# A change to a kernel

A Trainium2 kernel in raw Bass. Each change is traced through the code before it is run; then its result is given, and at the end why.

## The inputs

The reference program's inputs, by name, type and shape:

~~~text
dense_ctx: float32 [2048, 16]
ids: int32 [2048, 40]
tbl_0: float32 [125000, 64]
tbl_1: float32 [1000, 64]
tbl_2: float32 [12500, 64]
tbl_3: float32 [1000, 64]
tbl_4: float32 [125000, 64]
tbl_5: float32 [1250, 64]
tbl_6: float32 [125000, 64]
tbl_7: float32 [1250, 64]
tbl_8: float32 [1000, 64]
tbl_9: float32 [1000, 64]
tbl_10: float32 [1000, 64]
tbl_11: float32 [1000, 64]
tbl_12: float32 [1000, 64]
tbl_13: float32 [1000, 64]
tbl_14: float32 [1000, 64]
tbl_15: float32 [1250, 64]
tbl_16: float32 [1250, 64]
tbl_17: float32 [12500, 64]
tbl_18: float32 [1000, 64]
tbl_19: float32 [1000, 64]
tbl_20: float32 [1250, 64]
tbl_21: float32 [1000, 64]
tbl_22: float32 [1000, 64]
tbl_23: float32 [1250, 64]
tbl_24: float32 [12500, 64]
tbl_25: float32 [12500, 64]
tbl_26: float32 [12500, 64]
tbl_27: float32 [1250, 64]
tbl_28: float32 [1000, 64]
tbl_29: float32 [1000, 64]
tbl_30: float32 [12500, 64]
tbl_31: float32 [1250, 64]
tbl_32: float32 [12500, 64]
tbl_33: float32 [1250, 64]
tbl_34: float32 [1250, 64]
tbl_35: float32 [1250, 64]
tbl_36: float32 [1250, 64]
tbl_37: float32 [1250, 64]
tbl_38: float32 [1250, 64]
tbl_39: float32 [1250, 64]
W_top1: float32 [796, 512]
b_top1: float32 [512]
W_top2: float32 [512, 256]
b_top2: float32 [256]
W_top3: float32 [256, 1]
L0_rec_W: float32 [780, 64, 64]
~~~

## The kernel

This version passes the check below. Parts that the changes do not touch are left out, as marked.

~~~python
import concourse.bass as bass
from concourse import mybir
from contextlib import ExitStack
import itertools
BATCH, FIELDS, DIM = 2048, 40, 64
PAIRS = FIELDS * (FIELDS - 1) // 2
DENSE, H1, H2 = 16, 512, 256
P = 128
CB = 512
# ... lines 10 to 112 stand in the diff
def parts(c):
    return range(PARTS) if c == 0 else range(1)
def samples(c, q):
    width = CB // len(parts(c))
    return slice(q * width, (q + 1) * width)
def blocks_of(c, q):
    count = SUB // len(parts(c))
    return range(q * count, (q + 1) * count)
def part_of(c, n):
    return n * len(parts(c)) // N
# ... lines 123 to 146 stand in the diff
    out, count = [], [0] * GROUPS
# ... lines 148 to 154 stand in the diff
        out.append(sums)
    assert max(count) <= P
    return out
# ... lines 158 to 162 left out
def make_batches():
    out = []
    for c in range(CHUNKS):
        width = len(parts(c))
        batches = []
        for q in parts(c):
            for g in range(GROUPS):
                end = Z_FIRST[g + 1] if g < LAST_GROUP else N_COLUMNS
# ... lines 171 to 174 left out
BATCHES = make_batches()
SUMS_BEFORE = [sum(len(BATCHES[x]) for x in range(c)) for c in range(CHUNKS)]
def last_product(c, j):
    q, _, columns = BATCHES[c][j]
    return (q * N_COLUMNS + columns[-1]) // len(parts(c))
# ... lines 180 to 185 left out
for c in range(CHUNKS):
    for j, (q, g, _) in enumerate(BATCHES[c]):
        Z_GROUPS[c, g, q] = j
# ... lines 189 to 198 stand in the diff
        for n, s in enumerate(STEPS[c]):
            for t in tiles_used(s):
                needs.setdefault((c, part_of(c, n), t // 2), n)
# ... lines 202 to 206 left out
        for n, step in enumerate(STEPS[c]):
# ... lines 208 to 210 left out
EMB_LAST = make_emb_last()
def emb_at(c, t):
    return (c * TSTEPS + t // 2) % EMB_RING * 2 + t % 2
# ... lines 214 to 226 stand in the diff
    if c == 0 and q == 0:
        return 0
    i, j = f // 4, f % 4
    here = NEEDS[c, q, i]
    before = NEEDS[c, q, i - 1] if i else here - 4
    in_time = c * N + before + j * (here - before) / 4 - 14
    steady = SECOND_CHUNK + FIELD_STEPS * ((c - 1) * FIELDS + f) if c else FIRST_PART + FIELD_STEPS / PARTS * f
    return max(1, int(min(in_time, steady)))
# ... lines 235 to 250 left out
GATHERS, RING_USE, GATHERED = make_gathers()
RING_ORDER = list(RING_USE)
def make_order():
# ... lines 254 to 268 left out
    reduces, turns = [], []
    def add_sum():
        at, j = sums.pop(0)
        out.append(("sum", at, j))
        q, g, _ = BATCHES[at][j]
# ... lines 274 to 276 left out
    for c in range(CHUNKS):
        for n in range(N):
            while transposes and transposes[0][0] <= c * N + n:
# ... lines 280 to 292 stand in the diff
                at, j = add_sum()
                if j == len(BATCHES[at]) - 1:
# ... lines 295 to 317 stand in the diff
    ACT = mybir.ActivationFunctionType
    ctx = ExitStack()
    with ctx:
        def sb(name, shape, dt=f32):
# ... lines 322 to 336 stand in the diff
        ysb = h1[0:1, 0, :]
        w12s = sb("w12s", [P, 2, ZG, P])
        w3s = sb("w3s", [P, M2])
        b1s = sb("b1s", [P, M1])
        b2s = sb("b2s", [P, M2])
        ident = sb("ident", [P, P])
        band = sb("band", [P, 2 * TILE - 1])
        u = ctx.enter_context(nc.psum_tensor("u", [P, UBUF, 2, CB], f32))
        zacc = ctx.enter_context(nc.psum_tensor("zacc", [P, 2, CB], f32))
        index_loaded = sem("index_loaded")
        rest_loaded = sem("rest_loaded")
        small_loaded = sem("small_loaded")
        w12_loaded = [sem(f"w12_loaded{i}") for i in (0, 1)]
# ... lines 350 to 362 stand in the diff
        sums_done = sem("sums_done")
        z_copied = sem("z_copied")
        top_ready = sem("top_ready")
        top_copied = sem("top_copied")
        out_stored = sem("out_stored")
        block = ctx.enter_context(nc.Block())
        def z_blocks(c, q, count=1):
            first = q + (ZG * (c % 2) if q < ZTWO else 0)
            return z[:, first:first + count, :]
        @block.sync
# ... lines 373 to 386 stand in the diff
            pool.wait_ge(ident_made, 1)
# ... lines 388 to 419 stand in the diff
            act.dma_start(b1s[:, :], b1).then_inc(small_loaded, 16)
            act.dma_start(b2s[:, :], b2).then_inc(small_loaded, 16)
            def load_w12(b):
                if b % (M1 + M2) < M1:
                    act.dma_start(w12s[:, b % 2, :, :], w1[:, b % (M1 + M2), :, :]).then_inc(w12_loaded[b % 2], 16)
# ... lines 425 to 428 left out
            load_w12(1)
            def copy_emb(c, i, q, o):
                act.wait_ge(rows_transposed, TURN_OF[c, i, q] + 1)
# ... lines 432 to 437 stand in the diff
                act.wait_ge(sums_done, SUMS_BEFORE[c] + Z_GROUPS[c, g, q] + 1)
                free_z(c, 2 * g)
                at = samples(c, q)
                nc.scalar.activation(z_blocks(c, 2 * g, 2)[:, :, at], zacc[:, :, at], ACT.Copy).then_inc(z_copied, 1)
# ... lines 442 to 444 left out
            def free_z(c, q):
                if c and q >= ZTWO:
                    act.wait_ge(top_ready, (c - 1) * TOP_GROUPS +
                                (TOP_GROUPS if H2_BLOCK <= q < H2_BLOCK + M2 else M1))
            def copy_turned(c, x, o):
                act.wait_ge(rows_turned, 2 * c + x + 1)
                first = ROW_BLOCK + 2 * x
# ... lines 452 to 454 left out
                else:
                    ins = nc.scalar.activation(z[0:DENSE_ROW, first, :], u[0:DENSE_ROW, BUFFER[o], 0, :], ACT.Copy)
                ins.then_inc(z_copied, 1)
# ... lines 458 to 472 stand in the diff
                acc = u[:, BUFFER[o], 0, :]
                act.wait_ge(top_ready, c * TOP_GROUPS + group + 1)
                if layer == 1:
# ... lines 476 to 487 left out
                if layer == 3:
                    act.wait_ge(top_copied, (c + 1) * TOP_GROUPS)
                    act.dma_start(y[:, c * CB:(c + 1) * CB], ysb).then_inc(out_stored, 16)
# ... lines 491 to 501 left out
            act.wait_ge(out_stored, CHUNKS * 16)
        @block.vector
        def _(dve):
# ... lines 505 to 531 stand in the diff
                if c or m >= PRING:
# ... lines 533 to 570 stand in the diff
                    multiply(o[1], o[2], o)
                elif o[0] == "reduce" and o[1] * N + o[2] in ON_VECTOR:
                    reduce_row(o[1], o[2])
        @block.tensor
        def _(pe):
            def buffer_free(o):
                last = BEFORE[o]
                if last is None:
                    return
                if last[0] == "pairs":
                    pe.wait_ge(prod_ready, last[1] * N + last[2] + 1)
                elif last[0] == "transpose":
                    pe.wait_ge(emb_ready, TURN_OF[last[1:]] + 1)
                elif last[0] == "turn":
                    pe.wait_ge(z_copied, Z_COPY[last[1], ROW_BLOCK + 2 * last[2], 0])
                else:
                    pe.wait_ge(top_copied, last[1] * TOP_GROUPS + last[2] + 1)
            def transpose_step(c, i, q, b):
                for h in (0, 1):
                    t = 2 * i + h
                    if t < FT:
                        pe.wait_ge(first_gathered[t], GATHERED[c, q, t] * 16)
                    else:
                        ring = RING_USE[c, q, t] % GRING
                        pe.wait_ge(rows_gathered[ring], GATHERED[c, q, t] * 16)
                    for s in blocks_of(c, q):
                        x = first_fields[:, c % 2, s, t * P:(t + 1) * P] if t < FT else gathered[:, ring, s, :]
                        last = nc.tensor.transpose(u[:, b, h, s * P:(s + 1) * P], x, ident[:, :])
                last.then_inc(rows_transposed, 1)
            seen = set()
# ... lines 601 to 630 stand in the diff
                pe.wait_ge(prod_ready, c * N + COLUMNS[c][last_product(c, j)] + 1)
                before = Z_ORDER.index((c, g, q)) - 1
                if before >= 0 and (j == 0 or BATCHES[c][j - 1][:2] != (q, g)):
                    pe.wait_ge(z_copied, Z_COPY[Z_ORDER[before]])
                for m in columns:
                    x, i = divmod(q * N_COLUMNS + m, len(parts(c)))
                    for h, e, bank, cg, r in PLACES[m]:
                        half = slice(e * DIM, (e + 1) * DIM)
                        last = nc.tensor.matmul(zacc[TILE * cg:TILE * cg + TILE, bank, samples(c, q)],
                                                band[half, TILE - 1 - r:2 * TILE - 1 - r],
                                                prod[half, (c * N_COLUMNS + x) % PRING, h, samples(c, i)],
                                                start=(r == 0), stop=Z_LAST[g, bank, cg] == (m, h, e))
                last.then_inc(sums_done, 1)
# ... lines 644 to 655 stand in the diff
                acc = u[:, b, 0, :]
                if layer == 2 and m == 0:
                    pe.wait_ge(top_copied, c * TOP_GROUPS + M1)
                elif layer == 3:
                    pe.wait_ge(small_loaded, 3 * 16)
                    pe.wait_ge(top_copied, c * TOP_GROUPS + M1 + M2)
# ... lines 662 to 664 left out
                for q in range(count):
                    if layer == 1:
                        if m == 0:
                            pe.wait_ge(z_copied, Z_COPY[(c, ROW_BLOCK + (q - ROW_BLOCK) // 2 * 2, 0) if q >= ROW_BLOCK
# ... lines 669 to 671 left out
                        rows = LASTK if q == LAST_BLOCK else P
                        last = nc.tensor.matmul(acc, w12s[0:rows, m % 2, q, :], z_blocks(c, q)[0:rows, 0, :],
                                                start=(q == 0), stop=(q == count - 1))
                    elif layer == 2:
                        last = nc.tensor.matmul(acc, w12s[:, (M1 + m) % 2, q, :], h1[:, q, :],
                                                start=(q == 0), stop=(q == count - 1))
                    else:
                        last = nc.tensor.matmul(acc[0:1, :], w3s[:, q:q + 1], h2[:, q, :],
                                                start=(q == 0), stop=(q == count - 1))
# ... lines 681 to 686 stand in the diff
                if o[0] == "pairs":
                    pair_step(o[1], o[2], BUFFER[o])
                elif o[0] == "transpose":
# ... lines 690 to 694 left out
                elif o[0] == "top":
                    top_group(o[1], o[2], BUFFER[o])
def z_rows():
    out = []
# ... lines 699 to 712 stand in the diff
    import numpy as np
    import concourse.bacc as bacc
    from concourse.bass_utils import run_bass_kernel_spmd
    nc = bacc.Bacc("TRN2", target_bir_lowering=False, num_devices=1)
    arrays = {}
    def given(name, a):
        a = np.ascontiguousarray(a)
        arrays[name] = a
        return nc.dram_tensor(name, a.shape, mybir.dt.from_np(a.dtype), kind="ExternalInput").ap()
    ids = np.asarray(inputs["ids"])
# ... lines 723 to 746 stand in the diff
        w1[row] = top1[p]
    w1[LAST_BLOCK * P + DENSE_ROW:LAST_BLOCK * P + LASTK] = top1[PAIRS:]
    w1 = given("w_top1", w1.reshape(ZG, P, M1, P).transpose(1, 2, 0, 3))
    w2 = given("w_top2", np.asarray(inputs["W_top2"]).reshape(M1, P, M2, P).transpose(1, 2, 0, 3))
    w3 = given("w_top3", np.asarray(inputs["W_top3"]).reshape(M2, P).T)
    b1 = given("b_top1", np.asarray(inputs["b_top1"]).reshape(M1, P).T)
# ... lines 753 to 758 stand in the diff
~~~

## The check

Each version is built for the chip and then run in the instruction-level simulator with its race detector on. The run must end, and the outputs must be finite and agree with the reference within bounds. A version can fail by a data race, a semaphore race, a deadlock, NaN or inf, wrong values, a read of memory that it has not written, or a refusal by the build. The simulator fills memory that was never written with NaN and refuses most reads of bytes that still belong to an earlier tile.

## Change 1, to the kernel above

~~~diff
--- before.py
+++ after.py
@@ -10,103 +10,143 @@
 CHUNKS = BATCH // CB
 SUB = CB // P
 T = FIELDS // 2
-FT = 8
-FF = 8
-RT = FF // 2
-ROWS_FROM = (4, 13)
-ROW_EVERY = 1.0
+FT = 4
+FF = 2 * FT
+ROW_REST = 4
 ROW_RING = 3
 REDUCE_LAG = 3
-VECTOR_EVERY = 3
+VECTOR_RING = 2
+VECTOR_EVERY = 5
+VECTOR_SPACE = 8
+POOL_RING = 2
+POOL_EVERY = 5
+LEVELS = (32, 16, 8, 4, 2, 1)
 TILE = 32
 TILES = P // TILE
 SUMB = 2
-PRING = 7
+PRING = 6
 LAG = 4
 UBUF = 3
 GRING = 4
-SLOT = 5
+SLOT = 4
 WRING = 7
+PIECE_RING = 3
+HUB = FT
+SWAP = T
+EARLY = 9
+EARLY_EVERY = 2
 ZTWO = 2
-EMB_RING = 12
+EMB_RING = 14
 TSTEPS = T // 2
 M1, M2 = H1 // P, H2 // P
 TOP_GROUPS = M1 + M2 + 1
 TOP_EVERY = 6
 TRANSPOSE_LEAD = 2
 LANDING = 9
-FIELD_STEPS = 3.8
+FIELD_STEPS = 4.2
 FIRST_PART = 48
-SECOND_CHUNK = 140
+SECOND_CHUNK = 130
 def pair(i, j):
     return i * FIELDS - i * (i + 1) // 2 + (j - i - 1)
-def make_steps():
-    columns, present = [], {}
-    for t in range(T):
-        present[t] = len(columns)
-        columns += [("col", k, t) for k in range(RT * sum(t >= first for first in ROWS_FROM), t)]
+def field(t, half):
+    return 2 * HUB + 1 - half if t == SWAP else 2 * t + half
+def make_columns():
+    columns = []
+    for t in range(HUB + 1, T):
+        new = [("col", k, t) for k in range(HUB + 1, t)]
         if t % 4 == 3:
-            columns += [("half", t - 3), ("half", t - 1)]
-    rows = [("row", t, s, a) for t in range(T) for a in (0, 1) if t >= ROWS_FROM[a] for s in range(SUB)]
-    steps, units, n_units = [], [], 0
-    row_units = {}
-    next_row = 0
+            first = len(columns) % 2
+            s = t - 3
+            own = s == HUB
+            halves = [("half", s, s + 1 if own else HUB, HUB), ("half", s + 2, SWAP, SWAP)]
+            low = [(s + 1, s + own), (s + 2, s + 1 + 2 * own), (s + 3, s + 3)][own:]
+            low = [(s + 2, s + 1), (s + 3, s + 3)] if own else [(s + 1, s), (s + 2, s + 1), (s + 3, s + 3)]
+            high = [(s + 1, s + 2), (s + 2, s + 3)] if own else [(s, s), (s + 1, s + 2), (s + 2, s + 3)]
+            hubs = [("hub",) + x + y for x, y in zip(low, high)]
+            new = new[:first] + halves + hubs + new[first:]
+        columns += new
+    return columns
+def banks_of(step):
+    return (step[1], step[1] + 1) if step[0] == "half" else (HUB, HUB) if step[0] == "hub" else (step[2], step[2])
+def moving(step, h, e):
+    if step[0] == "half":
+        return step[1] + h if h != e else step[2 + h]
+    return step[1 + 2 * h + e] if step[0] == "hub" else step[1]
+def fields_of(step, h, e):
+    return field(moving(step, h, e), h), field(banks_of(step)[h], e)
+RUNS = {0: (((6, 0, 5), (4, 5, 6), (6, 6, 8)), ((7, 0, 6), (5, 6, 8))),
+        1: (((4, 0, 4), (2, 4, 5), (0, 5, 6), (2, 6, 8)), ((5, 0, 4), (3, 4, 6), (1, 6, 8)))}
+AGAINST = {0: range(FF), 1: [f % FT for f in range(FF)]}
+ROW_TILES = list(range(FT, T)) + [0, 1]
+def runs_of(t):
+    return RUNS[t] if t in RUNS else tuple(((2 * t + h, 0, FF),) for h in (0, 1))
+def row_pairs(t):
+    out, seen = [], set()
+    for runs in runs_of(t):
+        for at, first, last in runs:
+            for f in AGAINST.get(t, range(FF))[first:last]:
+                new = f != at and (at, f) not in seen and (f, at) not in seen and (t not in RUNS or f < at or f == at + 1)
+                seen.add((at, f))
+                out.append((at, f) if new else None)
+    return out
+def tiles_used(step):
+    if step[0] == "two":
+        return tiles_used(step[1]) + tiles_used(step[2])
+    if step[0] == "row":
+        return sorted({at // 2 for runs in runs_of(step[1]) for at, _, _ in runs})
+    tiles = {*banks_of(step), *(moving(step, h, e) for h in (0, 1) for e in (0, 1))}
+    return sorted({HUB if t == SWAP else t for t in tiles})
+COLUMN_STEPS = make_columns()
+ROW_STEPS = [("row", t, s) for t in [1, 0] + ROW_TILES[:-2] for s in range(SUB)]
+N_COLUMNS = len(COLUMN_STEPS)
+PARTS = 2
+def make_whole():
+    steps, rows = [], list(ROW_STEPS)
+    every = (N_COLUMNS - ROW_REST) / len(rows)
+    for m, step in enumerate(COLUMN_STEPS):
+        while rows and m >= (len(ROW_STEPS) - len(rows)) * every:
+            assert max(tiles_used(rows[0])) <= max(max(tiles_used(x)) for x in COLUMN_STEPS[:m + 1])
+            steps.append(rows.pop(0))
+        steps.append(step)
+    assert not rows
+    return steps
+def make_first():
+    steps = []
+    for q in range(PARTS):
+        twos = [("two", *COLUMN_STEPS[m:m + 2], q) for m in range(0, N_COLUMNS, 2)]
+        rows = [("row", x[1], q * SUB // PARTS + x[2] // PARTS) for x in ROW_STEPS if x[2] % PARTS == 0]
+        mixed = []
+        if q == 0:
+            for i in range(EARLY // 2 + 1):
+                now = [x for x in rows if max(tiles_used(x)) // 2 <= i]
+                ready = [x for x in twos if max(tiles_used(x)) // 2 <= i]
+                rows, twos = rows[len(now):], twos[len(ready):]
+                mixed += spread(ready, now)
+        steps += mixed + spread(twos, rows)
+    return steps
+def spread(columns, rows):
+    every = (len(columns) + 1) / (len(rows) + 1)
+    out = []
     for m in range(len(columns) + 1):
-        while rows and (m == len(columns) or
-                        m >= max(present[rows[0][1]], next_row)):
-            step = rows.pop(0)
-            next_row = max(m, next_row) + ROW_EVERY
-            piece = step[1], step[3]
-            if piece not in row_units:
-                n_units += -n_units % (WRING * SLOT) if n_units % (WRING * SLOT) > WRING * SLOT - RT else 0
-                row_units[piece] = n_units
-                n_units += RT
-            steps.append(step)
-            units.append([row_units[piece]])
-        if m < len(columns):
-            steps.append(columns[m])
-            units.append([n_units])
-            n_units += 1
-    n_units += -n_units % SLOT
-    return columns, steps, units, n_units
-COLUMN_STEPS, WHOLE, WHOLE_UNITS, N_UNITS = make_steps()
-WSLOTS = N_UNITS // SLOT
-assert WSLOTS * SLOT == N_UNITS
-def make_first():
-    steps, units = [], []
-    for q in range(PARTS):
-        held = None
-        for step, unit in zip(WHOLE, WHOLE_UNITS):
-            if step[0] == "row":
-                if step[2] % PARTS == 0:
-                    steps.append(("row", step[1], q * SUB // PARTS + step[2] // PARTS, step[3]))
-                    units.append(unit)
-            elif held is None:
-                held = step, unit
-            else:
-                steps.append(("two", held[0], step, q))
-                units.append(held[1] + unit)
-                held = None
-        assert held is None
-    return steps, units
-PARTS = 2
-FIRST, FIRST_UNITS = make_first()
+        count = len(rows) if m == len(columns) else min(len(rows), int((m + 1) / every))
+        out += rows[sum(x[0] == "row" for x in out):count]
+        out += columns[m:m + 1]
+    return out
+WHOLE = make_whole()
+FIRST = make_first()
 N = len(WHOLE)
 assert len(FIRST) == N
 STEPS = [FIRST] + [WHOLE] * (CHUNKS - 1)
-UNITS = [FIRST_UNITS] + [WHOLE_UNITS] * (CHUNKS - 1)
 COLUMNS = [[n for n, s in enumerate(steps) if s[0] != "row"] for steps in STEPS]
 ROWS = [[n for n, s in enumerate(steps) if s[0] == "row"] for steps in STEPS]
-N_COLUMNS = len(COLUMN_STEPS)
-assert all(len(x) == N_COLUMNS for x in COLUMNS)
+assert all(len(x) == N_COLUMNS // (PARTS if c == 0 else 1) * (PARTS if c == 0 else 1) for c, x in enumerate(COLUMNS))
 GROUPS = 2
 LAST_GROUP = GROUPS - 1
 ROW_BLOCK = 2 * GROUPS
-ROW_PIECES = [(t, a) for a in (0, 1) for t in range(ROWS_FROM[a], T)]
-ROW_BLOCKS = -(-len(ROW_PIECES) * 2 * FF // P)
+ROW_BLOCKS = -(-len(ROW_TILES) * 2 * FF // P)
 ZG = ROW_BLOCK + ROW_BLOCKS
 LAST_BLOCK = ZG - 1
-DENSE_ROW = len(ROW_PIECES) * 2 * FF - (ROW_BLOCKS - 1) * P
+DENSE_ROW = len(ROW_TILES) * 2 * FF - (ROW_BLOCKS - 1) * P
 LASTK = DENSE_ROW + DENSE
 assert LASTK <= P
 H2_BLOCK = 2
@@ -123,24 +163,33 @@
 def stream(c, q):
     return q if c == 0 else PARTS - 1 + c
 STREAMS = stream(CHUNKS - 1, 0) + 1
-def slots_of(c, n):
-    width = RT if STEPS[c][n][0] == "row" else 1
-    return sorted({x // SLOT for u in UNITS[c][n] for x in (u, u + width - 1)})
-for n in ROWS[-1]:
-    assert WHOLE_UNITS[n][0] // (WRING * SLOT) == (WHOLE_UNITS[n][0] + RT - 1) // (WRING * SLOT)
-SLOT_DONE = {}
-for c in range(CHUNKS):
-    for n in range(N):
-        for s in slots_of(c, n):
-            SLOT_DONE[stream(c, part_of(c, n)), s] = c * N + n
-def w_load(p, s):
-    return p * -(-(WSLOTS - s % WRING) // WRING) + s // WRING + 1
-def w_before(p, s):
-    return (p, s - WRING) if s >= WRING else (p - 1, max(x for x in range(WSLOTS) if x % WRING == s))
-def units_of(step):
-    return (((0, 1), (1, 0)),) if step[0] == "half" else (((0, 0), (0, 1)), ((1, 0), (1, 1)))
-Z_FIRST = (0, max(m for m in range(0, N_COLUMNS, SUMB * PARTS)
-                  if sum(len(units_of(s)) for s in COLUMN_STEPS[:m]) <= P))
+WSLOTS = N_COLUMNS // SLOT
+assert WSLOTS * SLOT == N_COLUMNS
+def column_of(c, n):
+    return len(parts(c)) * COLUMNS[c].index(n) % N_COLUMNS
+def slot_of(c, n):
+    return stream(c, part_of(c, n)) * WSLOTS + column_of(c, n) // SLOT
+def make_pieces():
+    out = []
+    for c in range(CHUNKS):
+        for n in ROWS[c]:
+            x = stream(c, part_of(c, n)), STEPS[c][n][1]
+            if x not in out:
+                out.append(x)
+    return out
+PIECES = make_pieces()
+PIECE = {x: i for i, x in enumerate(PIECES)}
+def piece_of(c, n):
+    return PIECE[stream(c, part_of(c, n)), STEPS[c][n][1]]
+SLOT_DONE = {slot_of(c, n): c * N + n for c in range(CHUNKS) for n in COLUMNS[c]}
+PIECE_DONE = {piece_of(c, n): c * N + n for c in range(CHUNKS) for n in ROWS[c]}
+def make_loads():
+    out = [(SLOT_DONE.get(x - WRING, -1), 2 * x / WRING, "slot", x) for x in range(STREAMS * WSLOTS)]
+    out += [(PIECE_DONE.get(x - PIECE_RING, -1), 2 * x / PIECE_RING - 1, "piece", x) for x in range(len(PIECES))]
+    return [x[2:] for x in sorted(out)]
+LOADS = make_loads()
+Z_FIRST = (0, P // 2)
+assert Z_FIRST[1] % (SUMB * PARTS) == 0
 def group_at(m):
     return max(g for g in range(GROUPS) if Z_FIRST[g] <= m)
 def make_places():
@@ -148,7 +197,7 @@
     for m, step in enumerate(COLUMN_STEPS):
         g = group_at(m)
         sums = []
-        for halves in units_of(step):
+        for halves in (((0, 0), (0, 1)), ((1, 0), (1, 1))):
             k = count[g]
             count[g] += 1
             sums += [(h, e, e, k % TILES, k // TILES) for h, e in halves]
@@ -189,10 +238,6 @@
 Z_ORDER = list(Z_GROUPS)
 TOPS = [(1, m, ZG) for m in range(M1)] + [(2, m, M1) for m in range(M2)] + [(3, 0, M2)]
 assert len(TOPS) == TOP_GROUPS
-def tiles_used(step):
-    if step[0] == "two":
-        return tiles_used(step[1]) + tiles_used(step[2])
-    return [step[1], step[2]] if step[0] == "col" else [step[1]] if step[0] == "row" else [step[1], step[1] + 1]
 def make_needs():
     needs = {}
     for c in range(CHUNKS):
@@ -214,13 +259,26 @@
 def emb_before(c, i):
     x = c * TSTEPS + i - EMB_RING
     return EMB_LAST[divmod(x, TSTEPS)] if x >= 0 else None
+def last_batch_step(c, j):
+    return c * N + COLUMNS[c][last_product(c, j)] + LAG
+def make_top_steps():
+    out = []
+    for c in range(1, CHUNKS):
+        batches = [j for j in range(len(BATCHES[c])) if j % TOP_EVERY == 0]
+        out += [last_batch_step(c, j) for j in batches[:TOP_GROUPS]]
+    return out
+TOP_STEPS = make_top_steps()
 def make_reducers():
-    on_scalar, on_vector = [], []
-    for c in range(CHUNKS):
-        for r, n in enumerate(ROWS[c]):
-            (on_vector if r % VECTOR_EVERY == VECTOR_EVERY - 1 else on_scalar).append(c * N + n)
-    return on_scalar, on_vector
-ON_SCALAR, ON_VECTOR = make_reducers()
+    rows = [c * N + n for c in range(CHUNKS) for n in ROWS[c]]
+    early = [x for x in rows if x < N // PARTS and max(tiles_used(FIRST[x])) <= EARLY]
+    on_vector = set(early[EARLY_EVERY - 1::EARLY_EVERY])
+    on_vector.update([x for x in rows if x < N and x not in early][VECTOR_EVERY - 1::VECTOR_EVERY])
+    for at in TOP_STEPS:
+        on_vector.update([x for x in rows if x <= at and x // N == at // N][-VECTOR_RING:])
+    others = [x for x in rows if x >= N and x not in on_vector]
+    on_pool = set(others[POOL_EVERY - 1::POOL_EVERY])
+    return [x for x in rows if x not in on_vector and x not in on_pool], sorted(on_vector), sorted(on_pool)
+ON_SCALAR, ON_VECTOR, ON_POOL = make_reducers()
 def reduced_in(c, which):
     return sum(x < (c + 1) * N for x in which)
 def issue_step(c, q, f):
@@ -280,13 +338,15 @@
                 out.append(("transpose",) + transposes.pop(0)[1:])
             out.append(("pairs", c, n))
             if n in ROWS[c]:
-                reduces.append((c * N + n + REDUCE_LAG, c, n))
+                at = c * N + n
+                visits = [x for x in TOP_STEPS if at <= x < at + VECTOR_SPACE and x // N == c]
+                reduces.append((min(visits) if at in ON_VECTOR and visits else at + REDUCE_LAG, c, n))
+                reduces.sort()
             while reduces and reduces[0][0] <= c * N + n:
                 _, at, r = reduces.pop(0)
                 out.append(("reduce", at, r))
-                if r == ROWS[at][-1]:
-                    turns.append((c * N + n + LAG, at, 0))
-                    turns.append((c * N + n + LAG, at, 1))
+                if c * N + n >= at * N + ROWS[at][-1] and not any(x[1] == at for x in reduces):
+                    turns += [(c * N + n + LAG, at, x) for x in (0, 1)]
             while turns and turns[0][0] <= c * N + n:
                 out.append(("turn",) + turns.pop(0)[1:])
             while sums and sums[0][0] * N + COLUMNS[sums[0][0]][last_product(*sums[0])] + LAG <= c * N + n:
@@ -295,23 +355,28 @@
                     tops = [("top", at, group) for group in range(TOP_GROUPS)]
                 elif tops and j % TOP_EVERY == 0:
                     out.append(tops.pop(0))
-    for _, at, r in reduces:
-        out.append(("reduce", at, r))
-        if r == ROWS[at][-1]:
-            turns += [(0, at, 0), (0, at, 1)]
-    for turn in turns:
-        out.append(("turn",) + turn[1:])
+    out += [("reduce", at, r) for _, at, r in reduces]
     while sums:
         add_sum()
+    if reduces:
+        turns += [(0, CHUNKS - 1, x) for x in (0, 1)]
+    out += [("turn",) + turn[1:] for turn in turns]
     out += [("top", CHUNKS - 1, group) for group in range(TOP_GROUPS)]
     return out
 ORDER = make_order()
+def make_pool_order():
+    out = [(issue_step(c, q, 2 * t + e), "gather", c, q, t, e) for c, q, t in GATHERS for e in (0, 1)]
+    for x in ON_POOL:
+        place = max([i for i, o in enumerate(out) if o[0] <= x + 1], default=-1) + 1
+        out.insert(place, (x + 1, "reduce", x))
+    return [o[1:] for o in out]
+POOL_ORDER = make_pool_order()
 USES = [o for o in ORDER if o[0] in ("pairs", "transpose", "turn", "top")]
 BUFFER = {o: i % UBUF for i, o in enumerate(USES)}
 BEFORE = {o: USES[i - UBUF] if i >= UBUF else None for i, o in enumerate(USES)}
 Z_COPIES = [o[1:] if o[0] == "copy z" else (o[1], ROW_BLOCK + 2 * o[2], 0) for o in ORDER if o[0] in ("copy z", "turn")]
 Z_COPY = {x: i + 1 for i, x in enumerate(Z_COPIES)}
-def pair_tower(nc, ids, tables, w_pairs, dense, w1, b1, w2, b2, w3, y):
+def pair_tower(nc, ids, tables, w_pairs, w_rows, dense, w1, b1, w2, b2, w3, y):
     f32 = mybir.dt.float32
     i32, u32 = mybir.dt.int32, mybir.dt.uint32
     ALU = mybir.AluOpType
@@ -322,15 +387,18 @@
             return ctx.enter_context(nc.sbuf_tensor(name, shape, dt))
         def sem(name):
             return ctx.enter_context(nc.semaphore(name))
-        weights = sb("weights", [P, WRING * SLOT * P])
+        weights = sb("weights", [P, WRING, SLOT, P])
+        row_weights = sb("row_weights", [P, PIECE_RING, FF * DIM])
         index = sb("index", [P, CHUNKS * SUB * FIELDS], i32)
-        first_fields = sb("first_fields", [P, 2, SUB, FT * P])
+        first_fields = sb("first_fields", [P, 2, SUB, FF * DIM])
         gathered = sb("gathered", [P, GRING, SUB, P])
         emb = sb("emb", [P, 2 * EMB_RING, CB])
+        emb_swap = sb("emb_swap", [P, 2, CB])
         prod = sb("prod", [P, PRING, 2, CB])
         row_prod = sb("row_prod", [P, ROW_RING, 2, FF * DIM])
-        row_prod_v = sb("row_prod_v", [P, 2, FF * DIM])
-        row_sums = sb("row_sums", [P, SUB, ROW_BLOCKS * P])
+        row_prod_p = sb("row_prod_p", [P, POOL_RING, 2, FF * DIM])
+        row_prod_v = sb("row_prod_v", [P, VECTOR_RING, 2, FF * DIM])
+        row_sums = sb("row_sums", [P, 2, SUB, ROW_BLOCKS * P])
         z = sb("z", [P, ZG + ZTWO, CB])
         h1 = sb("h1", [P, M1, CB])
         h2 = z[:, H2_BLOCK:H2_BLOCK + M2, :]
@@ -350,13 +418,17 @@
         dense_loaded = sem("dense_loaded")
         ident_made = sem("ident_made")
         band_made = sem("band_made")
+        sums_cleared = sem("sums_cleared")
         w_loaded = [sem(f"w_loaded{i}") for i in range(WRING)]
+        piece_loaded = [sem(f"piece_loaded{i}") for i in range(PIECE_RING)]
         first_gathered = [sem(f"first_gathered{t}") for t in range(FT)]
         rows_gathered = [sem(f"rows_gathered{i}") for i in range(GRING)]
         rows_transposed = sem("rows_transposed")
         emb_ready = sem("emb_ready")
         rows_reduced = sem("rows_reduced")
         rows_reduced_v = sem("rows_reduced_v")
+        rows_reduced_p = sem("rows_reduced_p")
+        halved = sem("halved")
         rows_turned = sem("rows_turned")
         u_ready = sem("u_ready")
         prod_ready = sem("prod_ready")
@@ -373,14 +445,18 @@
         def _(sp):
             first = len(blocks_of(0, 0)) * FIELDS
             sp.dma_start(index[:, 0:first], ids[:, 0:first]).then_inc(index_loaded, 16)
-            for p in range(STREAMS):
-                for s in range(WSLOTS):
-                    if p == 0 and s == WRING:
-                        sp.dma_start(index[:, first:], ids[:, first:]).then_inc(rest_loaded, 16)
-                    if p or s >= WRING:
-                        sp.wait_ge(u_ready, SLOT_DONE[w_before(p, s)] + 1)
-                    at = s % WRING * SLOT * P
-                    sp.dma_start(weights[:, at:at + SLOT * P], w_pairs[s, :, :]).then_inc(w_loaded[s % WRING], 16)
+            for i, (kind, x) in enumerate(LOADS):
+                if i == WRING + PIECE_RING:
+                    sp.dma_start(index[:, first:], ids[:, first:]).then_inc(rest_loaded, 16)
+                if kind == "slot":
+                    if x >= WRING:
+                        sp.wait_ge(u_ready, SLOT_DONE[x - WRING] + 1)
+                    sp.dma_start(weights[:, x % WRING, :, :], w_pairs[x % WSLOTS, :, :, :]).then_inc(w_loaded[x % WRING], 16)
+                else:
+                    if x >= PIECE_RING:
+                        sp.wait_ge(u_ready, PIECE_DONE[x - PIECE_RING] + 1)
+                    sp.dma_start(row_weights[:, x % PIECE_RING, :], w_rows[ROW_TILES.index(PIECES[x][1]), :, :]
+                                 ).then_inc(piece_loaded[x % PIECE_RING], 16)
         @block.gpsimd
         def _(pool):
             pool.memset(ident[:, :], 0.0).then_inc(ident_made, 1)
@@ -388,32 +464,52 @@
             pool.affine_select(out=ident[:, :], in_=ident[:, :], compare_op=ALU.not_equal, fill=1.0, base=0,
                                pattern=[[-1, P]], channel_multiplier=1).then_inc(ident_made, 1)
             pool.wait_ge(index_loaded, 16)
-            for c, q, t in GATHERS:
-                if (c, q, t) == (0, 1, 0):
+            def gather(c, q, t, e):
+                if (c, q, t, e) == (0, 1, 0, 0):
                     pool.wait_ge(rest_loaded, 16)
-                if t < FT:
+                if e == 0 and t < FT:
                     if c >= 2 and t == 0:
                         pool.wait_ge(prod_ready, (c - 2) * N + ROWS[c - 2][-1] + 1)
                     if c >= 2:
                         pool.wait_ge(rows_transposed, TURN_OF[c - 2, t // 2, len(parts(c - 2)) - 1] + 1)
-                elif RING_USE[c, q, t] >= GRING:
+                elif e == 0 and RING_USE[c, q, t] >= GRING:
                     at, part, tile = RING_ORDER[RING_USE[c, q, t] - GRING]
                     pool.wait_ge(rows_transposed, TURN_OF[at, tile // 2, part] + 1)
-                for e in (0, 1):
-                    if issue_step(c, q, 2 * t + e):
-                        pool.wait_ge(prod_ready, issue_step(c, q, 2 * t + e))
-                    for s in blocks_of(c, q):
-                        col = (c * SUB + s) * FIELDS + 2 * t + e
-                        if t < FT:
-                            to = first_fields[:, c % 2, s, t * P + e * DIM:t * P + (e + 1) * DIM]
-                            done = first_gathered[t]
-                        else:
-                            to = gathered[:, RING_USE[c, q, t] % GRING, s, e * DIM:(e + 1) * DIM]
-                            done = rows_gathered[RING_USE[c, q, t] % GRING]
-                        pool.indirect_dma_start(
-                            out=to, out_offset=None, in_=tables[2 * t + e],
-                            in_offset=bass.IndirectOffsetOnAxis(ap=index[:, col:col + 1].bitcast(u32), axis=0),
-                        ).then_inc(done, 16)
+                if issue_step(c, q, 2 * t + e):
+                    pool.wait_ge(prod_ready, issue_step(c, q, 2 * t + e))
+                for s in blocks_of(c, q):
+                    col = (c * SUB + s) * FIELDS + 2 * t + e
+                    if t < FT:
+                        to = first_fields[:, c % 2, s, t * P + e * DIM:t * P + (e + 1) * DIM]
+                        done = first_gathered[t]
+                    else:
+                        to = gathered[:, RING_USE[c, q, t] % GRING, s, e * DIM:(e + 1) * DIM]
+                        done = rows_gathered[RING_USE[c, q, t] % GRING]
+                    pool.indirect_dma_start(
+                        out=to, out_offset=None, in_=tables[2 * t + e],
+                        in_offset=bass.IndirectOffsetOnAxis(ap=index[:, col:col + 1].bitcast(u32), axis=0),
+                    ).then_inc(done, 16)
+            def reduce_row(at):
+                c, n = divmod(at, N)
+                r = ON_POOL.index(at)
+                pool.wait_ge(prod_ready, at + 1)
+                if c >= 2 and at == min(x for x in ON_POOL if x >= c * N):
+                    pool.wait_ge(rows_turned, 2 * (c - 1))
+                _, t, s = STEPS[c][n]
+                q = 2 * ROW_TILES.index(t) * FF
+                x = row_prod_p[:, r % POOL_RING, :, :].rearrange("p h (f d) -> p (h f) d", d=DIM)
+                for i, width in enumerate(LEVELS):
+                    if i:
+                        pool.wait_ge(halved, r * (len(LEVELS) - 1) + i)
+                    last = i == len(LEVELS) - 1
+                    to = row_sums[:, c % 2, s, q:q + 2 * FF].unsqueeze(2) if last else x[:, :, 0:width]
+                    nc.gpsimd.tensor_tensor(to, x[:, :, 0:width], x[:, :, width:2 * width], ALU.add
+                                            ).then_inc(rows_reduced_p if last else halved, 1)
+            for o in POOL_ORDER:
+                if o[0] == "gather":
+                    gather(*o[1:])
+                else:
+                    reduce_row(o[1])
         @block.scalar
         def _(act):
             act.dma_start(w3s[:, :], w3).then_inc(small_loaded, 16)
@@ -432,6 +528,12 @@
                 if emb_before(c, i) is not None:
                     act.wait_ge(prod_ready, emb_before(c, i) + 1)
                 at = samples(c, q)
+                if i == HUB // 2:
+                    if c >= 2:
+                        act.wait_ge(prod_ready, (c - 1) * N)
+                    for h in (0, 1):
+                        to, of = slice((1 - h) * DIM, (2 - h) * DIM), slice(h * DIM, (h + 1) * DIM)
+                        nc.scalar.activation(emb_swap[to, c % 2, at], u[of, BUFFER[o], HUB % 2, at], ACT.Copy)
                 first = emb_at(c, 2 * i)
                 nc.scalar.activation(emb[:, first:first + 2, at], u[:, BUFFER[o], :, at], ACT.Copy).then_inc(emb_ready, 1)
             def copy_z(c, g, q):
@@ -458,15 +560,15 @@
             def reduce_rows(c, n):
                 act.wait_ge(prod_ready, c * N + n + 1)
                 r = ON_SCALAR.index(c * N + n)
-                if c and n == ROWS[c][0]:
-                    act.wait_ge(rows_turned, 2 * c)
-                _, t, s, a = STEPS[c][n]
+                if c >= 2 and c * N + n == min(x for x in ON_SCALAR if x >= c * N):
+                    act.wait_ge(rows_turned, 2 * (c - 1))
+                _, t, s = STEPS[c][n]
                 slot = r % ROW_RING
                 for h in (0, 1):
                     for f in range(FF):
-                        q = (2 * ROW_PIECES.index((t, a)) + h) * FF + f
+                        q = (2 * ROW_TILES.index(t) + h) * FF + f
                         x = row_prod[:, slot, h, f * DIM:(f + 1) * DIM]
-                        last = nc.scalar.activation(x, x, ACT.Copy, accum_out=row_sums[:, s, q:q + 1])
+                        last = nc.scalar.activation(x, x, ACT.Copy, accum_out=row_sums[:, c % 2, s, q:q + 1])
                 last.then_inc(rows_reduced, 1)
             def copy_top(c, group, o):
                 layer, m, _ = TOPS[group]
@@ -505,27 +607,39 @@
             dve.memset(band[:, :], 0.0).then_inc(band_made, 1)
             dve.wait_ge(band_made, 1)
             dve.memset(band[:, TILE - 1:TILE], 1.0).then_inc(band_made, 1)
+            dve.memset(row_sums[:, :, :, ROW_BLOCKS * P - P + DENSE_ROW:], 0.0).then_inc(sums_cleared, 1)
             def multiply(c, n, o):
                 step = STEPS[c][n]
                 products = u[:, BUFFER[o], :, :]
                 q = part_of(c, n)
                 dve.wait_ge(u_ready, c * N + n + 1)
                 if step[0] == "row":
-                    _, _, s, a = step
-                    x = first_fields[:, c % 2, s:s + 1, a * FF * DIM:(a + 1) * FF * DIM].broadcast_to([P, 2, FF * DIM])
+                    _, t, s = step
+                    if t in RUNS and AGAINST[t][-1] < FT:
+                        x = first_fields[:, c % 2, s:s + 1, 0:FT * DIM].broadcast_to([P, 4, FT * DIM])
+                        products = products.rearrange("p h (i s) -> p (h i) s", i=2)
+                    else:
+                        x = first_fields[:, c % 2, s:s + 1, :].broadcast_to([P, 2, FF * DIM])
                     if c * N + n in ON_VECTOR:
                         r = ON_VECTOR.index(c * N + n)
-                        result = row_prod_v[:, :, :]
-                        if r:
-                            dve.wait_ge(rows_reduced_v, r)
+                        result = row_prod_v[:, r % VECTOR_RING, :, :]
+                        if r >= VECTOR_RING:
+                            dve.wait_ge(rows_reduced_v, r - VECTOR_RING + 1)
+                    elif c * N + n in ON_POOL:
+                        r = ON_POOL.index(c * N + n)
+                        result = row_prod_p[:, r % POOL_RING, :, :]
+                        if r >= POOL_RING:
+                            dve.wait_ge(rows_reduced_p, r - POOL_RING + 1)
                     else:
                         r = ON_SCALAR.index(c * N + n)
                         result = row_prod[:, r % ROW_RING, :, :]
                         if r >= ROW_RING:
                             dve.wait_ge(rows_reduced, r - ROW_RING + 1)
-                    if n == min(x for x in ROWS[c] if part_of(c, x) == q and STEPS[c][x][3] == a):
-                        for t in range(a * RT, (a + 1) * RT):
+                    if n == min(x for x in ROWS[c] if part_of(c, x) == q):
+                        for t in range(FT):
                             dve.wait_ge(first_gathered[t], GATHERED[c, q, t] * 16)
+                    if len(x.shape) == len(products.shape) and x.shape[1] == 4:
+                        result = result.rearrange("p h (i s) -> p (h i) s", i=2)
                     nc.vector.tensor_tensor(result, products, x, ALU.mult).then_inc(prod_ready, 1)
                     return
                 m = COLUMNS[c].index(n)
@@ -533,38 +647,37 @@
                     dve.wait_ge(sums_done, PRODUCT_SUMMED[c * N_COLUMNS + m - PRING])
                 dve.wait_ge(emb_ready, TURN_OF[c, max(tiles_used(step)) // 2, q] + 1)
                 result = prod[:, (c * N_COLUMNS + m) % PRING, :, :]
-                if step[0] == "half":
-                    t = emb_at(c, step[1])
-                    x = emb[:, t:t + 2, :]
-                elif step[0] == "col":
-                    t = emb_at(c, step[2])
-                    x = emb[:, t:t + 1, :].broadcast_to([P, 2, CB])
-                else:
+                if step[0] == "two":
                     width = CB // PARTS
                     at = samples(c, q)
+                    t, last = (emb_at(c, banks_of(x)[0]) for x in step[1:3])
                     if step[1][0] == "half":
-                        t = emb_at(c, step[1][1])
                         x = emb[:, t:t + 4, at].rearrange("p (i h) s -> p h i s", h=2)
                         products = products.rearrange("p h (i s) -> p h i s", s=width)
                         result = result.rearrange("p h (i s) -> p h i s", s=width)
-                    elif step[1][2] == step[2][2]:
-                        t = emb_at(c, step[1][2])
+                    elif t == last:
                         x = emb[:, t:t + 1, at].broadcast_to([P, 4, width])
                         products = products.rearrange("p h (i s) -> p (h i) s", s=width)
                         result = result.rearrange("p h (i s) -> p (h i) s", s=width)
                     else:
-                        t, last = emb_at(c, step[1][2]), emb_at(c, step[2][2])
                         x = emb[:, t:last + 1:last - t, at].unsqueeze(1).broadcast_to([P, 2, 2, width])
                         products = products.rearrange("p h (i s) -> p h i s", s=width)
                         result = result.rearrange("p h (i s) -> p h i s", s=width)
+                else:
+                    t = emb_at(c, banks_of(step)[0])
+                    if step[0] == "half":
+                        x = emb[:, t:t + 2, :]
+                    else:
+                        x = emb[:, t:t + 1, :].broadcast_to([P, 2, CB])
                 nc.vector.tensor_tensor(result, products, x, ALU.mult).then_inc(prod_ready, 1)
             def reduce_row(c, n):
                 dve.wait_ge(prod_ready, c * N + n + 1)
-                if c and c * N + n == min(x for x in ON_VECTOR if x >= c * N):
-                    dve.wait_ge(rows_turned, 2 * c)
-                _, t, s, a = STEPS[c][n]
-                q = 2 * ROW_PIECES.index((t, a)) * FF
-                nc.vector.tensor_reduce(row_sums[:, s, q:q + 2 * FF], row_prod_v[:, :, :].rearrange("p h (f d) -> p (h f) d", d=DIM),
+                if c >= 2 and c * N + n == min(x for x in ON_VECTOR if x >= c * N):
+                    dve.wait_ge(rows_turned, 2 * (c - 1))
+                _, t, s = STEPS[c][n]
+                q = 2 * ROW_TILES.index(t) * FF
+                x = row_prod_v[:, ON_VECTOR.index(c * N + n) % VECTOR_RING, :, :].rearrange("p h (f d) -> p (h f) d", d=DIM)
+                nc.vector.tensor_reduce(row_sums[:, c % 2, s, q:q + 2 * FF], x,
                                         mybir.AxisListType.X, ALU.add).then_inc(rows_reduced_v, 1)
             for o in ORDER:
                 if o[0] == "pairs":
@@ -601,30 +714,41 @@
             def pair_step(c, n, b):
                 step = STEPS[c][n]
                 q = part_of(c, n)
-                p = stream(c, q)
-                for s in slots_of(c, n):
-                    if (p, s) not in seen:
-                        seen.add((p, s))
-                        pe.wait_ge(w_loaded[s % WRING], w_load(p, s) * 16)
+                if step[0] == "row":
+                    x = piece_of(c, n)
+                    if ("piece", x) not in seen:
+                        seen.add(("piece", x))
+                        pe.wait_ge(piece_loaded[x % PIECE_RING], (x // PIECE_RING + 1) * 16)
+                else:
+                    x = slot_of(c, n)
+                    if ("slot", x) not in seen:
+                        seen.add(("slot", x))
+                        pe.wait_ge(w_loaded[x % WRING], (x // WRING + 1) * 16)
                 t = max(tiles_used(step))
                 if (c, q, "tile", t // 2) not in seen:
                     seen.add((c, q, "tile", t // 2))
                     pe.wait_ge(emb_ready, TURN_OF[c, t // 2, q] + 1)
+                if step[0] == "row":
+                    for h in (0, 1):
+                        half = slice(h * DIM, (h + 1) * DIM)
+                        for (at, first, end), g in itertools.product(runs_of(step[1])[h], range(TILES)):
+                            samples_of = slice(step[2] * P + g * TILE, step[2] * P + (g + 1) * TILE)
+                            places = slice(first * DIM, end * DIM)
+                            last = nc.tensor.matmul(u[g * TILE:(g + 1) * TILE, b, h, places],
+                                                    emb[half, emb_at(c, at // 2), samples_of],
+                                                    row_weights[half, x % PIECE_RING, places], start=True, stop=True)
+                    last.then_inc(u_ready, 1)
+                    return
                 columns = step[1:3] if step[0] == "two" else [step]
-                for i, (part, unit) in enumerate(zip(columns, UNITS[c][n])):
-                    w = unit % (WRING * SLOT) * P
+                for i, part in enumerate(columns):
+                    unit = (column_of(c, n) + i) % SLOT
                     to = samples(c, i) if step[0] == "two" else slice(0, CB)
                     for h, g in itertools.product((0, 1), range(TILES)):
                         half = slice(h * DIM, (h + 1) * DIM)
                         of = slice(g * TILE, (g + 1) * TILE)
-                        if step[0] == "row":
-                            first = step[2] * P + g * TILE
-                            last = nc.tensor.matmul(u[of, b, h, to], emb[half, emb_at(c, t), first:first + TILE],
-                                                    weights[half, w:w + RT * P], start=True, stop=True)
-                        else:
-                            x = emb[half, emb_at(c, part[1] + (h if part[0] == "half" else 0)), samples(c, q)]
-                            last = nc.tensor.matmul(u[of, b, h, to], weights[half, w + g * TILE:w + (g + 1) * TILE], x,
-                                                    start=True, stop=True)
+                        t = moving(part, h, g * TILE // DIM)
+                        y = emb_swap[half, c % 2, samples(c, q)] if t == SWAP else emb[half, emb_at(c, t), samples(c, q)]
+                        last = nc.tensor.matmul(u[of, b, h, to], weights[half, x % WRING, unit, of], y, start=True, stop=True)
                 last.then_inc(u_ready, 1)
             def sum_step(c, j):
                 q, g, columns = BATCHES[c][j]
@@ -644,12 +768,13 @@
             def turn_rows(c, x, b):
                 pe.wait_ge(rows_reduced, reduced_in(c, ON_SCALAR))
                 pe.wait_ge(rows_reduced_v, reduced_in(c, ON_VECTOR))
+                if c:
+                    pe.wait_ge(rows_reduced_p, reduced_in(c, ON_POOL))
                 for g in range(2) if x == 0 else range(1):
                     first = (2 * x + g) * P
-                    rows = P if x == 0 else DENSE_ROW
                     for s in range(SUB):
-                        last = nc.tensor.transpose(u[0:rows, b, g, s * P:(s + 1) * P],
-                                                   row_sums[:, s, first:first + rows], ident[:, :])
+                        last = nc.tensor.transpose(u[:, b, g, s * P:(s + 1) * P], row_sums[:, c % 2, s, first:first + P],
+                                                   ident[:, :])
                 last.then_inc(rows_turned, 1)
             def top_group(c, group, b):
                 layer, m, count = TOPS[group]
@@ -681,6 +806,7 @@
                 last.then_inc(top_ready, 1)
             pe.wait_ge(ident_made, 2)
             pe.wait_ge(band_made, 2)
+            pe.wait_ge(sums_cleared, 1)
             for o in ORDER:
                 if o[0] in ("pairs", "transpose", "turn", "top"):
                     buffer_free(o)
@@ -699,14 +825,9 @@
     for m, s in enumerate(COLUMN_STEPS):
         for h, e, bank, cg, r in PLACES[m]:
             row = (2 * group_at(m) + bank) * P + TILE * cg + r
-            if s[0] == "half":
-                t = s[1] + h
-                out.append((row, pair(2 * t, 2 * t + 1)))
-            else:
-                out.append((row, pair(2 * s[1] + h, 2 * s[2] + e)))
-    for r, (t, a) in enumerate(ROW_PIECES):
-        for h in (0, 1):
-            out += [(ROW_BLOCK * P + r * 2 * FF + h * FF + f, pair(a * FF + f, 2 * t + h)) for f in range(FF)]
+            out.append((row, pair(*sorted(fields_of(s, h, e)))))
+    for r, t in enumerate(ROW_TILES):
+        out += [(ROW_BLOCK * P + r * 2 * FF + i, pair(*sorted(x))) for i, x in enumerate(row_pairs(t)) if x]
     assert sorted(p for _, p in out) == list(range(PAIRS))
     return out
 def kernel(**inputs):
@@ -723,24 +844,19 @@
     ids = given("ids", ids.reshape(CHUNKS * SUB, P, FIELDS).transpose(1, 0, 2).reshape(P, -1))
     tables = [given(f"tbl_{f}", np.asarray(inputs[f"tbl_{f}"])) for f in range(FIELDS)]
     w = np.asarray(inputs["L0_rec_W"])
-    w_pairs = np.zeros((2, DIM, N_UNITS, P), w.dtype)
-    for n, step in enumerate(WHOLE):
-        at = WHOLE_UNITS[n][0]
-        for h in (0, 1):
-            if step[0] == "half":
-                t = step[1] + h
-                own = w[pair(2 * t, 2 * t + 1)]
-                if h == 0:
-                    w_pairs[0, :, at, DIM:] = own
-                else:
-                    w_pairs[1, :, at, :DIM] = own.T
-            elif step[0] == "col":
-                for e in (0, 1):
-                    w_pairs[h, :, at, e * DIM:(e + 1) * DIM] = w[pair(2 * step[1] + h, 2 * step[2] + e)]
-            else:
-                for f in range(FF):
-                    w_pairs[h, :, at + f // 2, f % 2 * DIM:(f % 2 + 1) * DIM] = w[pair(step[3] * FF + f, 2 * step[1] + h)].T
-    w_pairs = given("w_pairs", w_pairs.reshape(P, WSLOTS, SLOT * P).transpose(1, 0, 2))
+    def matrix(at, other):
+        return w[pair(at, other)] if at < other else w[pair(other, at)].T
+    w_pairs = np.zeros((2, DIM, N_COLUMNS, P), w.dtype)
+    for m, step in enumerate(COLUMN_STEPS):
+        for h, e in itertools.product((0, 1), (0, 1)):
+            w_pairs[h, :, m, e * DIM:(e + 1) * DIM] = matrix(*fields_of(step, h, e))
+    w_pairs = given("w_pairs", w_pairs.reshape(P, WSLOTS, SLOT, P).transpose(1, 0, 2, 3))
+    w_rows = np.zeros((len(ROW_TILES), 2, DIM, FF, DIM), w.dtype)
+    for r, t in enumerate(ROW_TILES):
+        for i, x in enumerate(row_pairs(t)):
+            if x:
+                w_rows[r, i // FF, :, i % FF, :] = matrix(*x)
+    w_rows = given("w_rows", w_rows.reshape(len(ROW_TILES), P, FF * DIM))
     top1 = np.asarray(inputs["W_top1"])
     w1 = np.zeros((ZG * P, H1), top1.dtype)
     for row, p in z_rows():
@@ -753,6 +869,6 @@
     b2 = given("b_top2", np.asarray(inputs["b_top2"]).reshape(M2, P).T)
     dense = given("dense", np.asarray(inputs["dense_ctx"]).T)
     y = nc.dram_tensor("y", (BATCH, 1), mybir.dt.float32, kind="ExternalOutput").ap()
-    pair_tower(nc, ids, tables, w_pairs, dense, w1, b1, w2, b2, w3, y.rearrange("b o -> o b"))
+    pair_tower(nc, ids, tables, w_pairs, w_rows, dense, w1, b1, w2, b2, w3, y.rearrange("b o -> o b"))
     r = run_bass_kernel_spmd(nc, [arrays], core_ids=[0])
     return r.results[0]["y"]
~~~

### Trace

1. The hunks, in order.
 - Constants, columns, rows: `FT` 8→4, `PRING` 7→6, `EMB_RING` 12→14, `SLOT` 5→4; new "hub" columns, `RUNS`, `make_whole`, `make_first`, `spread`.
 - Weights: units become slots plus pieces; `LOADS`, `Z_FIRST=(0,64)`.
 - `make_places`: both steps now have two units. `tiles_used` moves up.
 - Reducers: `TOP_STEPS`, `ON_POOL`; `make_order` with sorted reduces; `POOL_ORDER`.
 - Buffers: `row_weights`, `emb_swap`, `row_prod_p`, a `row_prod_v` ring of 2, doubled `row_sums`; semaphores `sums_cleared`, `piece_loaded`, `rows_reduced_p`, `halved`.
 - SP loads by `LOADS`; Pool gathers and reduces; ACT writes `emb_swap`; DVE clears, multiplies and reduces; PE pair and turn steps change.
 - Host: `z_rows`, `w_pairs`, `w_rows`.

2. Counts. Columns for t=5..19: 105 "col", 8 "half", 11 "hub", so 124 = 31 slots of 4. Each covers 4 pairs: 496. Rows: 16 tiles × 16 = 256, plus the pairs inside fields 0..7. `RUNS[1]` gives 01, 02, 03, 12, 13, 23 and 4,5 against 0..3 (14). `RUNS[0]` gives 6 against 0..4, 45, 67, 7 against 0..5, 56 (14). 256+28+496 = 780 = PAIRS. N = 124+72 = 196, and chunk 0 has 2×(62+36) = 196. Group 0 holds 128 sums in each bank and group 1 holds 120. These close.

3. Do the hubs cover tile 4 exactly once? For s=4: halves give 8-9, 10-11, 10-8, 9-11, 12-13, 14-15, 9-12, 8-15; the hubs give 12-8, 10-9, 11-8, 13-9, 14-8, 14-9, 13-8, 15-9. Both 8 and 9 meet 10..15 once. The general s checks the same way. The duplicate first `low` line is overwritten.

4. Matmul operands. `y = emb_swap[half, ...]` has field 9 in half 0, as `field(SWAP,0)=9`; ACT copies `u[of, ..., HUB % 2, at]` into the opposite half. Row half h always writes bank h, so different row tiles do not share a bank. Row runs repeat `start=True` in one bank, which clears bits, not data, and nothing accumulates there, as the Trainium skill's PSUM page states. Columns of zero weight still receive a finite zero.

5. DVE views. `("two", half, half)` reads `emb[:, t:t+4, at]`; halves start at an even index because of `first = len(columns) % 2`. (hub, col) gives t=4, last=11: slice `4:12:7`, two elements. (hub, hub) gives t==last. For t=1, `x` is four fields broadcast to [P,4,256], and products and result are both rearranged to that. For t=0 the other branch gives [P,2,512]. The shapes agree.

6. `emb_swap` order. The two unsignalled activations precede the `emb_ready` activation on ACT, a strict FIFO; the summing activations use the same last-increment form. The reader waits on a turn of tile 6 or 7 or later, after turn 2. Reuse at chunk c waits `prod_ready >= (c-1)*N`, which covers every product of c-2, hence its matmuls. It closes.

7. SP loads. The first 10 entries have key -1, and `WRING + PIECE_RING` is 10. Slot x waits for `SLOT_DONE[x-7]+1` and piece x for `PIECE_DONE[x-3]+1`. Sorting by the freeing step means every load ahead of one in the queue is freed no later. PE waits `(x // 7 + 1) * 16`, and a semaphore's next DMA starts only after its use, so counts do not mix.

8. Space in bytes per partition: weights 14336, row_weights 6144, index 2560, first_fields 16384, gathered 8192, emb 57344, emb_swap 4096, prod 24576, row_prod 12288, row_prod_p 8192, row_prod_v 8192, row_sums 12288, z 18432, h1 8192, w12s 7168, small about 800. The total is about 209,180 against about 212,800. It fits.

9. `row_sums`. `DENSE_ROW` = 288-256 = 32; columns 288..383 of both halves are cleared and PE waits `sums_cleared`. The others are written by reductions before `turn_rows`, which waits for all three engines. Reuse for c≥2 waits `rows_turned >= 2*(c-1)`, both turns of chunk c-2.

10. Vector ring of 2. Early chunk 0 rows are n=0..7 in a run, then 8, 10, 12, 14. Vector takes 1, 3, 5, 7, 10, 14. Row 5 waits for row 1's reduction, put out after step 4; row 7 for row 3's, after step 6; row 10 for row 5's, after step 8. For later chunks the two rows before a visit are reduced at that visit or 3 steps on, before the next pair. No self-wait.

11. Pool reduction. Level i waits `halved >= r*5+i`, and five levels increment it, so each level sees the last one complete across cores. Source and destination are SBUF, and the last output [P,16,1] matches its inputs. Reuse of `row_prod_p` waits `rows_reduced_p`.

12. `PRING` 6: product 2j+6 waits for batch j, which PE issues 4 steps after column 2j+1, while column 2j+6 is at least 5 steps on. It closes.

13. Can a gather block a Pool reduction that Vector needs? For c=3, t=8, `steady` = 466+67 = 533, and the ring waits for turn (3,2) of tile 4. Pool rows lie about 14 steps apart late in chunk 2, with two buffers. If that turn were placed only just before its need at step 589, rows from 533 to 578 would exhaust the ring and everything would stop. If transposes follow the gather's landing (`LANDING = 9`), the turn comes near 521 and nothing blocks. The lines that place transposes are left out. The 14-pair `emb` ring lets turns 0..5 of a chunk run before the previous chunk ends, which suits early placement. For c=2 even late placement passes: Pool waits from 365 to about 391, at most two Pool rows fall there, and the row turn comes after step 393.

14. PE's `turn_rows` on chunk 1 is ordered at 386+3+4 = 393, after turns (2,2) and (2,3), so its wait on Pool can be met. At the end, chunk 3's turns come from the remaining list.

15. In weighing, the arithmetic, shapes, hazards and space all close. The riskiest new access is the Pool reduction queued among gathers, whose progress depends on unseen transpose placement; its data order is closed by `pool.wait_ge(halved, ...)` and `dve.wait_ge(rows_reduced_p, ...)`. The forecast is a pass, with deadlock as the remaining risk.

Verdict before the run: it passes the check (chance of passing: 69 in 100).

### Result

The version passed the check.

## Why change 1 passed

A near version deadlocked:

~~~text
DeadlockException: Deadlock detected!
simulate(): machine quiescent with 18 timeline(s) still parked — deadlock:
  Core 0: PE waits for ACT, ACT waits for PE.
  Core 0: PE is stuck at I-14033 (EventSemaphore, just before kernel.py:776): emb_ready (Sem128) is 24 and must be >= 25. ACT I-4111 (Activation, kernel.py:538) would add 1, but comes 19 instructions after I-4090, where ACT is stuck; 25 more instructions would add to it.
  Core 0: ACT is stuck at I-4090 (Activation, kernel.py:571): rows_turned (Sem133) is 0 and must be >= 2. PE I-14041 (Matmult, kernel.py:776) would add 1, but comes 8 instructions after I-14033, where PE is stuck; 7 more instructions would add to it.
~~~

From that version to this one (the hunks that bear on the fault; 4 others are left out):

~~~diff
--- before.py
+++ after.py
@@ -399,5 +399,5 @@
         row_prod_p = sb("row_prod_p", [P, POOL_RING, 2, FF * DIM])
         row_prod_v = sb("row_prod_v", [P, VECTOR_RING, 2, FF * DIM])
-        row_sums = sb("row_sums", [P, SUB, ROW_BLOCKS * P])
+        row_sums = sb("row_sums", [P, 2, SUB, ROW_BLOCKS * P])
         z = sb("z", [P, ZG + ZTWO, CB])
         h1 = sb("h1", [P, M1, CB])
@@ -561,6 +561,6 @@
                 act.wait_ge(prod_ready, c * N + n + 1)
                 r = ON_SCALAR.index(c * N + n)
-                if c and c * N + n == min(x for x in ON_SCALAR if x >= c * N):
-                    act.wait_ge(rows_turned, 2 * c)
+                if c >= 2 and c * N + n == min(x for x in ON_SCALAR if x >= c * N):
+                    act.wait_ge(rows_turned, 2 * (c - 1))
                 _, t, s = STEPS[c][n]
                 slot = r % ROW_RING
@@ -569,5 +569,5 @@
                         q = (2 * ROW_TILES.index(t) + h) * FF + f
                         x = row_prod[:, slot, h, f * DIM:(f + 1) * DIM]
-                        last = nc.scalar.activation(x, x, ACT.Copy, accum_out=row_sums[:, s, q:q + 1])
+                        last = nc.scalar.activation(x, x, ACT.Copy, accum_out=row_sums[:, c % 2, s, q:q + 1])
                 last.then_inc(rows_reduced, 1)
             def copy_top(c, group, o):
@@ -774,5 +774,5 @@
                     first = (2 * x + g) * P
                     for s in range(SUB):
-                        last = nc.tensor.transpose(u[:, b, g, s * P:(s + 1) * P], row_sums[:, s, first:first + P],
+                        last = nc.tensor.transpose(u[:, b, g, s * P:(s + 1) * P], row_sums[:, c % 2, s, first:first + P],
                                                    ident[:, :])
                 last.then_inc(rows_turned, 1)
~~~

The weak place is `row_sums` being reused while ACT, DVE and PE follow one `ORDER`. Row 194 is the last of chunk 0; its reduce is placed at 197 and its turns at 197 + `LAG` = 201. Chunk 1 now starts with a row at step 196, which is a scalar row, and its reduce stands at 199, before those turns.

In the near version ACT stopped at that reduce on `rows_turned, 2 * c`: 0, must be >= 2. PE stopped just before the turn's transposes on `emb_ready` 24, must be >= 25. `turn_rows` itself waits only on the reduce semaphores, so this is likely `buffer_free` for a preceding transpose. Its ACT copy came 19 instructions after the stuck one.

Here `row_sums` has two halves chosen by `c % 2`, and ACT waits only `if c >= 2`, for `2 * (c - 1)`. Chunk 2's first reduce, at 395, needs the turns from 201. The rule comes from the code and the message: a wait must not need work that follows, on another engine, something later in the waiter's own queue.

The old kernel also had one buffer and `2 * c`. Its chunk's first row came after eight columns, so its reduce stood 11 steps in, past any turn of the previous chunk (at most 6 steps in).

The trace in hindsight. The forecast was right. Step 9 is nearest to the cause: it ties `rows_turned >= 2*(c-1)` to chunk c-2 and closes reuse as a data hazard, but it never asks whether the wait can be met in `ORDER`.

Step 10 is false in "then 8, 10, 12, 14": early rows also stand at 15, 17, 19 and 21, so "Vector takes 1, 3, 5, 7, 10, 14" lacks 17 and 21. The ring still holds: row 17 needs row 10's reduce, after step 13, and row 21 needs row 14's, after step 17.

Step 13 guessed at transpose placement, which is left out, and step 14's order after turns (2,2) and (2,3) rests on it too. The pass shows that neither deadlocks in the simulator, not where the transposes lie; a chip was not run.

To carry over. When steps are reordered so that a chunk's first reduction comes earlier, place it in the issue order against the previous chunk's last consumer. If it comes first, check that its reuse wait does not need work behind it in its own queue.
